# A change to a kernel

A Trainium2 kernel in raw Bass. Each change is traced through the code before it is run; then its result is given, and at the end why.

## The inputs

From the reference program:

~~~python
kernel_name = 'mk_decoder_postln_d1_seqx_r4_6bf86f'
~~~

The reference program's inputs, by name, type and shape:

~~~text
x: float32 [16, 100, 512]
ctx_512: float32 [16, 361, 128]
L0_attn_Wq: float32 [512, 512]
L0_attn_bq: float32 [512]
L0_attn_Wk: float32 [128, 512]
L0_attn_bk: float32 [128]
L0_attn_Wv: float32 [128, 512]
L0_attn_bv: float32 [128]
L0_attn_Wo: float32 [512, 512]
L0_attn_bo: float32 [512]
L0_xattn_Wq: float32 [512, 512]
L0_xattn_Wkv_expand: float32 [1024, 128]
L0_xattn_Wout: float32 [512, 512]
L0_ffn_gate_w: float32 [8, 512]
L0_ffn_expert_w: float32 [8, 512, 512]
L0_ffn_expert_b: float32 [8, 512]
~~~

## The kernel

This version passes the check below. Parts that the changes do not touch are left out, as marked.

~~~python
from contextlib import ExitStack
import concourse.bass as bass
from concourse import mybir
F32 = mybir.dt.float32
F32R = mybir.dt.float32r
U32 = mybir.dt.uint32
ALU = mybir.AluOpType
ACT = mybir.ActivationFunctionType
AX_X = mybir.AxisListType.X
B, T, D, P = 16, 100, 512, 128
KC = D // P
HQ, HKV, HD = 32, 8, 16
J = HQ // HKV
XH, XD = 16, 32
XC = 4
KVW = HKV * HD
QKW = D + KVW
QKVW = D + 2 * KVW
E = 8
EPS = 1e-5
SELF_SCALE = HD ** -0.5
CROSS_SCALE = XD ** -0.5
VPITCH = P + HD
XRECIPS = 6
GB = 4
NG = B // GB
GT = GB * T
LO = 32
def build_decoder(nc, x, xT, ctxT, w_qkv, b_qkv, w_o, b_o, w_xkv, w_xq, w_xo, w_gate, w_exp, b_exp,
                  rope_cos, rope_sin, ident_c, select_c, causal_c, causal_t_c, expert_ids_c, out):
    with ExitStack() as ctx:
        def sb(name, shape, dt=F32, stack=ctx):
            return stack.enter_context(nc.sbuf_tensor(name, shape, dt))
        def sem(name):
            return ctx.enter_context(nc.semaphore(name))
# ... lines 36 to 118 left out
        moe_zeroed = sem("moe_zeroed")
        gate_loaded = sem("gate_loaded")
        ids_loaded = sem("ids_loaded")
        eb_loaded = sem("eb_loaded")
# ... lines 123 to 125 left out
        t2_even = sem("t2_even")
        t2_odd = sem("t2_odd")
        gate_done = sem("gate_done")
        logits_ready = sem("logits_ready")
        top_ready = sem("top_ready")
        top_index = sem("top_index")
        top_step = sem("top_step")
# ... lines 133 to 141 left out
        xg_split = sem("xg_split")
        xg_used = sem("xg_used")
        y_done = sem("y_done")
        summed_t = sem("summed_t")
        yt_done = sem("yt_done")
        ew_high = sem("ew_high")
        ew_split = sem("ew_split")
        fin_stats = sem("fin_stats")
        fin_mom = sem("fin_mom")
        fin_eps = sem("fin_eps")
        fin_rstd = sem("fin_rstd")
        fin_ready = sem("fin_ready")
        qkv_loaded = [sem(f"qkv_loaded{k}") for k in range(4)]
        w_loaded = {n: sem(f"w_loaded_{n}") for n in ("o", "xkv", "xq", "xo")}
        ew_loaded = [sem(f"ew_loaded{e}") for e in range(E)]
        fin_free = [sem(f"fin_free{i}") for i in range(GB)]
        banks = ctx.enter_context(nc.psum_tensor("banks", [P, 8, 512], F32))
        PJ = [banks[:, 0, :], banks[:, 1, :]]
        PT = [banks[:, 2, :], banks[:, 3, :]]
        PU = [banks[:, 4, :], banks[:, 5, :]]
        PO = [banks[:, 6, :], banks[:, 7, :]]
        TB = [banks[:, i, :] for i in (2, 3, 0, 1)]
        PY = [banks[:, 4 + i, :] for i in range(KC)]
        with ExitStack() as same_place:
            def room(name, shape, dt=F32):
                return sb(name, shape, dt, same_place)
            gT = room("gT", [P, NG, GT], F32R)
            gT_hi, gT_lo = gT[0:E], gT[LO:LO + E]
            sumT = room("sumT", [P, KC, GT])
            eb_in = sumT[0:E].rearrange("e c n -> e (c n)")[:, 0:D]
            eb_hi = room("eb_hi", [P, D], F32R)
            eb_lo = room("eb_lo", [P, D], F32R)
            spread = room("spread", [P, E], F32R)
            pick = room("pick", [T, 2, B, E])
            fin = room("fin", [T, GB, D])
            with ExitStack() as same_again:
                xg_in1 = sb("xg_in1", [P, KC, GB, T], F32, same_again)
            xg_lo1 = room("xg_lo1", [P, KC, GB, T], F32R)
        x2_full = sb("x2", [P, B, D])
        x2 = x2_full[0:T]
        w_landing = x2_full[:].rearrange("p b d -> p (b d)")
        ident = sb("ident", [P, P])
        ident_r = sb("ident_r", [P, P], F32R)
        minus_half = sb("minus_half", [T, 1])
        eps_col = sb("eps_col", [T, 1])
        def three_passes(out, a_hi, a_lo, b_hi, b_lo, first=True, last=True):
            nc.tensor.matmul(out, a_hi, b_hi, start=first, stop=False)
            nc.tensor.matmul(out, a_hi, b_lo, start=False, stop=False)
            return nc.tensor.matmul(out, a_lo, b_hi, start=False, stop=last)
        with ExitStack() as attn:
            def asb(name, shape, dt=F32):
                return sb(name, shape, dt, attn)
            weights = [("qkv", w_qkv, KC, QKVW), ("o", w_o, KC, D), ("xkv", w_xkv, 1, 2 * D),
                       ("xq", w_xq, KC, D), ("xo", w_xo, KC, D)]
            w_order = {name: i for i, (name, *_) in enumerate(weights[1:])}
# ... lines 197 to 258 left out
            def chunked(src):
                return src.rearrange("(c p) n -> p c n", p=P)
            def pipeline(eng, step):
                for it in range(3):
                    step(it, True, it >= 1, it >= 2, True)
                with eng.Fori(3, B - 1) as it:
                    step(it, True, True, True, True)
                step(B - 1, True, True, True, False)
                step(B, False, True, True, False)
                step(B + 1, False, False, True, False)
            with nc.Block() as block:
                @block.sync
                def _(sp):
                    def load_weight(n, src):
                        sp.dma_start(landing[n], chunked(src)).then_inc(w_loaded[n], 16)
                    def load_xT(b):
                        sp.wait_ge(x_split, b)
                        sp.dma_start(xT_in[:], xT.rearrange("(c p) (b t) -> b p c t", p=P, t=T)[b])\
                          .then_inc(xT_loaded, 16)
                    def load_xin(b):
                        sp.wait_ge(xres_ready, b)
                        sp.dma_start(xin[:], x[b]).then_inc(xin_loaded, 16)
                    def load_ctx(b):
                        sp.wait_ge(c_split, b)
                        sp.dma_start(cT_in[:], ctxT.rearrange("p (b t) -> b p t", t=T)[b])\
                          .then_inc(ctx_loaded, 16)
                    load_xT(0)
                    for k in range(KC):
                        sp.dma_start(landing["qkv"][:, k], chunked(w_qkv)[:, k]).then_inc(qkv_loaded[k], 16)
                    for dst, src in ((ident, ident_c), (bias_qkv, b_qkv), (cos_t, rope_cos), (sin_t, rope_sin),
                                     (bias_o, b_o), (select_in, select_c), (causal_in, causal_c), (causal_t_in, causal_t_c)):
                        sp.dma_start(dst[:], src).then_inc(const_loaded, 16)
# ... lines 291 to 296 left out
                    def step(it, self_, cross, outp, more):
                        if more:
                            load_xT(it + 1)
                            load_xin(it + 1)
                            load_ctx(it + 1)
                    pipeline(sp, step)
                @block.scalar
                def _(act):
                    def copy(dst, src):
                        return nc.scalar.activation(dst, src, ACT.Copy)
                    def split_weight(n):
                        act.wait_ge(w_loaded[n], 16)
                        copy(w_hi[n][:], landing[n]).then_inc(w_high, 1)
                    def split_x(b):
                        act.wait_ge(xT_loaded, 16 * b + 16)
                        act.wait_ge(kv_done, b)
                        copy(xT_hi[:], xT_in[:]).then_inc(x_high, 1)
                    def copy_kT(b):
                        act.wait_ge(kt_done, b + 1)
                        for strip in range(4):
                            rows = slice(32 * strip, 32 * strip + 32)
                            copy(kT[rows, :, :, strip, :], PO[0][rows, 0:4 * T].rearrange("p (s h t) -> p s h t", s=2, h=2))\
                                .then_inc(kt_read, 1)
                    def high_qk(b):
                        act.wait_ge(roped, b + 1)
                        copy(q_parts[:, :, 0, :], qk[:, 0:D].rearrange("t (h d) -> t h d", d=HD))\
                            .then_inc(q_high, 1)
                        for dup in range(2):
                            copy(k_parts[:, 0, :, dup, :], qk[:, D:QKW].rearrange("t (h d) -> t h d", d=HD))\
                                .then_inc(k_high, 1)
# ... lines 327 to 330 left out
                    act.wait_ge(const_loaded, 16 * 8)
                    copy(ident_r[:], ident[:]).then_inc(const_ready, 1)
                    copy(select[:], select_in[:]).then_inc(const_ready, 1)
                    copy(causal[:], causal_in).then_inc(const_ready, 1)
# ... lines 335 to 338 left out
                    def step(it, self_, cross, outp, more):
                        b, c, y = it, it - 1, it - 2
                        if self_:
                            for n in range(2):
                                act.wait_ge(qt_done, 2 * b + n + 1)
                                copy(qT[:, n], PJ[n][:, 0:4 * T]).then_inc(qt_read, 1)
                        if cross:
                            act.wait_ge(x1t_done, c + 1)
# ... lines 347 to 349 left out
                            act.wait_ge(xv_done, c + 1)
                            copy(xv_wide[:, :, 0:XD], PJ[1][0:T, :].rearrange("t (h d) -> t h d", d=XD))\
                                .then_inc(xv_copied, 1)
                        if self_:
                            act.wait_ge(ctx_loaded, 16 * b + 16)
                            copy(cT_hi[:], cT_in[:]).then_inc(c_high, 1)
                        if isinstance(it, int) and it == 0:
                            for n in ("o", "xkv", "xq"):
                                split_weight(n)
                        if more:
                            split_x(b + 1)
                        if cross:
                            act.wait_ge(xq_done, c + 1)
                            copy(xq_tok[:], PJ[0][0:T, :]).then_inc(xq_copied, 1)
                        if outp:
                            act.wait_ge(cross_norm, 4 * y + 4)
                            copy(oxT_hi[:], oxT[:]).then_inc(oxt_high, 1)
                        if cross:
                            act.wait_ge(xqt_done, c + 1)
                            for strip in range(4):
                                rows = slice(32 * strip, 32 * strip + 32)
                                copy(xqT_hi[rows, :, strip, :], PJ[1][rows, 0:XC * T].rearrange("p (c t) -> p c t", c=XC))\
                                    .then_inc(xqt_high, 1)
                            act.wait_ge(xkt_done, c + 1)
# ... lines 374 to 390 left out
                        if cross:
                            act.wait_ge(mxt_done, c + 1)
                            copy(xmaxT[:], PJ[1][:, 0:XC * T]).then_inc(mxt_read, 1)
                        if isinstance(it, int) and it == 1:
                            split_weight("xo")
                        for i in range(XC):
# ... lines 397 to 401 left out
                            if cross:
                                act.wait_ge(stx_done, 4 * c + i + 1)
                                if self_:
                                    act.wait_ge(pv_done, 8 * b + 4 + i + 1)
                                else:
                                    act.wait_ge(pvx_done, 4 * c + i - 3)
                                nc.scalar.activation(probs[:, i], PU[i % 2][0:T, 0:XC * T], ACT.Exp,
# ... lines 409 to 414 left out
                    def split_x(b):
                        pool.wait_ge(x_high, b + 1)
                        nc.gpsimd.tensor_tensor(xT_lo[:], xT_in[:], xT_hi[:].bitcast(F32), ALU.subtract)\
                            .then_inc(x_split, 1)
# ... lines 419 to 479 left out
                def _(dve):
                    v = nc.vector
                    def low_part(dst, src, hi):
                        return v.tensor_tensor(dst, src, hi.bitcast(F32), ALU.subtract)
                    def split_weight(n):
                        dve.wait_ge(w_high, w_order[n] + 1)
                        low_part(w_lo[n][:], landing[n], w_hi[n][:]).then_inc(w_ready, 1)
# ... lines 487 to 514 left out
                    def low_q(b):
                        dve.wait_ge(q_high, b + 1)
                        low_part(q_parts[:, :, 1, :], qk[:, 0:D].rearrange("t (h d) -> t h d", d=HD),
                                 q_parts[:, :, 0, :]).then_inc(q_split, 1)
                    def cross_reciprocals(half, first, last):
                        cols = slice(first * T, last * T)
                        v.reciprocal(xrecip[:, cols], PT[half][:, cols]).then_inc(xrecip_done, 1)
                    def cross_normalise(i):
                        at = 64 * (i % 2)
                        v.tensor_tensor(oxT[XD * i:XD * i + XD, :], PT[i // 2][at:at + XD, 0:XC * T],
                                        xrecip[at + XD:at + 2 * XD, :], ALU.mult).then_inc(cross_norm, 1)
                    rotate(0, False)
                    low_q(0)
                    def step(it, self_, cross, outp, more):
# ... lines 529 to 555 left out
                        if cross:
                            for strip in range(4):
                                rows = slice(32 * strip, 32 * strip + 32)
                                dve.wait_ge(xqt_high, 4 * c + strip + 1)
                                low_part(xqT_lo[rows, :, strip, :], PJ[1][rows, 0:XC * T].rearrange("p (c t) -> p c t", c=XC),
                                         xqT_hi[rows, :, strip, :]).then_inc(xqt_split, 1)
                            dve.wait_ge(xkt_high, c + 1)
                            low_part(xkT_lo[:], PO[0][:, 0:XC * T].rearrange("p (c t) -> p c t", c=XC), xkT_hi[:])\
                                .then_inc(xkt_split, 1)
                        if outp:
                            dve.wait_ge(wxo_done, y + 1)
                            dve.wait_ge(x1_kept, y + 1)
                            v.tensor_tensor(summed_y[:], PT[0][0:T, :], x1_old[:], ALU.add).then_inc(yres_added, 1)
                            dve.wait_ge(yres_added, y + 1)
                            v.bn_stats(ystats[:], summed_y[:]).then_inc(ystats_done, 1)
                            dve.wait_ge(const_ready, 12)
                            dve.wait_ge(ystats_done, y + 1)
                            v.bn_aggr(ymoments[:], ystats[:]).then_inc(ymom_done, 1)
                        for i in range(XC):
                            if cross:
                                dve.wait_ge(sx_done, 4 * c + i + 1)
                                bank = (PJ[0], PT[1])[i % 2]
                                v.reduce_max(xrow_max[:, i].rearrange("q (h r) -> q h r", h=XC)[:, :, 2], bank[0:T, 0:XC * T].rearrange("q (c k) -> q c k", c=XC),
                                             AX_X).then_inc(sx_max, 1)
                            if i == 1 and outp:
# ... lines 581 to 583 left out
                        if self_:
                            for half in range(2):
# ... lines 586 to 591 left out
                                v.tensor_tensor(oT[64 * half:64 * half + 64, :], PO[half][0:P // 2, 0:J * T], recip[:],
                                                ALU.mult).then_inc(self_norm, 1)
                        if isinstance(it, int) and it == 1:
                            split_weight("xo")
                        if self_:
# ... lines 597 to 609 left out
                        if self_:
# ... lines 611 to 615 left out
                            dve.wait_ge(res_added, b + 1)
                            v.bn_stats(stats[:], summed[:]).then_inc(stats_done, 1)
                            dve.wait_ge(const_ready, 12)
                            dve.wait_ge(stats_done, b + 1)
# ... lines 620 to 634 left out
                    pipeline(dve, step)
                @block.tensor
                def _(pe):
                    mm = nc.tensor.matmul
                    def transposed(bank, tok):
                        for k in range(KC):
                            last = nc.tensor.transpose(bank[:, k * T:(k + 1) * T], tok[:, k * P:(k + 1) * P], ident[0:T, 0:T])
                        return last
                    def project_chunk(out, a_hi, a_lo, n, k, cols=slice(0, D)):
                        return three_passes(out, a_hi[:, k, :], a_lo[:, k, :], w_hi[n][:, k, cols], w_lo[n][:, k, cols],
                                            k == 0, k == KC - 1)
                    def project_qkv(k):
                        last_q = project_chunk(PJ[0][0:T, :], xT_hi, xT_lo, "qkv", k)
                        last_kv = project_chunk(PJ[1][0:T, 0:2 * KVW], xT_hi, xT_lo, "qkv", k, slice(D, QKVW))
                        if k == KC - 1:
                            last_q.then_inc(q_done, 1)
                            last_kv.then_inc(kv_done, 1)
                    def transpose_k(b):
                        pe.wait_ge(k_split, 2 * b + 2)
                        parts = k_parts[:].rearrange("t s h u d -> t (s h u d)")
                        for m in range(4):
                            last = mm(PO[0][:, m * T:(m + 1) * T], parts[:, m * P:(m + 1) * P], ident_r[0:T, 0:T],
                                      start=True, stop=True)
                        last.then_inc(kt_done, 1)
# ... lines 659 to 665 left out
                    def step(it, self_, cross, outp, more):
                        b, c, y = it, it - 1, it - 2
                        if self_:
# ... lines 669 to 671 left out
                            for n in range(2):
                                for m in range(4):
                                    last = mm(PJ[n][:, m * T:(m + 1) * T], parts[:, (4 * n + m) * P:(4 * n + m + 1) * P],
                                              ident_r[0:T, 0:T], start=True, stop=True)
                                last.then_inc(qt_done, 1)
                        if cross:
                            pe.wait_ge(x1_ready, c + 1)
                            transposed(PO[1], x1).then_inc(x1t_done, 1)
                            if isinstance(it, int) and it == 1:
                                pe.wait_ge(w_ready, w_order["xkv"] + 1)
                            pe.wait_ge(c_split, c + 1)
                            three_passes(PU[1][0:T, :], cT_hi[:], cT_lo[:], w_hi["xkv"][:, 0, 0:D], w_lo["xkv"][:, 0, 0:D])\
                                .then_inc(xk_done, 1)
                        for g in range(HKV):
                            if g == 1 and cross:
                                if self_:
                                    pe.wait_ge(qt_read, 2 * b + 2)
                                three_passes(PJ[1][0:T, :], cT_hi[:], cT_lo[:], w_hi["xkv"][:, 0, D:2 * D],
                                             w_lo["xkv"][:, 0, D:2 * D]).then_inc(xv_done, 1)
                                if isinstance(it, int) and it == 1:
                                    pe.wait_ge(w_ready, w_order["xq"] + 1)
                            if self_:
# ... lines 694 to 705 left out
                            if cross and 1 <= g <= KC:
                                if g == 1:
                                    pe.wait_ge(x1t_split, c + 1)
                                last = project_chunk(PJ[0][0:T, :], x1T_hi, x1T_lo, "xq", g - 1)
                                if g == KC:
                                    last.then_inc(xq_done, 1)
                        if cross:
                            pe.wait_ge(xv_copied, c + 1)
                            pe.wait_ge(xq_copied, c + 1)
                            transposed(PJ[1], xq_tok).then_inc(xqt_done, 1)
                            transposed(PO[0], xk_tok).then_inc(xkt_done, 1)
                        if self_:
# ... lines 718 to 721 left out
                        if outp:
                            if isinstance(it, int) and it == 2:
                                pe.wait_ge(w_ready, w_order["xo"] + 1)
                            pe.wait_ge(oxt_split, y + 1)
                            for k in range(KC):
                                last = project_chunk(PT[0][0:T, :], oxT_hi, oxT_lo, "xo", k)
                            last.then_inc(wxo_done, 1)
                        def cross_scores(i):
                            bank = (PJ[0], PT[1])[i % 2]
                            if i >= 2:
                                pe.wait_ge(sx_max, 4 * c + i - 1)
                            mm(bank[0:T, 0:XC * T].rearrange("q (h k) -> q h k", h=XC), ident_r[0:T, 0:T],
                               causal[:].unsqueeze(1).to_broadcast([T, XC, T]), start=True, stop=False)
                            for h in range(XC):
                                last = mm(bank[0:T, h * T:(h + 1) * T], xqT_hi[:, h, i, :], xkT_hi[:, h, :],
                                          start=False, stop=h == XC - 1)
                            last.then_inc(sx_done, 1)
                        def scores_t(g):
                            gh, bank = g // 4, PU[g % 2][0:T, 0:J * T]
                            mm(bank, select[:, g:g + 1].to_broadcast([P, T]), maxT[:], start=True, stop=False)
                            mm(bank, kT[:, 0, gh, g % 4, :], qT[:, gh], start=False, stop=False)
                            mm(bank, kT[:, 1, gh, g % 4, :], qT[:, gh], start=False, stop=True)\
                                .then_inc(st_done, 1)
                        def values(g):
                            pe.wait_ge(exp_done, 8 * b + g + 1)
                            stationary = v_wide[:, g // 4].rearrange("k h n -> k (h n)")[:, (g % 4) * P:(g % 4 + 1) * P]
                            mm(PO[g // 4][:, 0:J * T], stationary, probs[:, g % 4].rearrange("k j q -> k (j q)"),
                               start=(g % 4 == 0), stop=(g % 4 == 3)).then_inc(pv_done, 1)
# ... lines 750 to 762 left out
                        if cross:
                            pe.wait_ge(sx_max, 4 * c + 4)
                            for h in range(4):
                                last = mm(PJ[1][:, h * T:(h + 1) * T], xrow_max[:, h, :], ident_r[0:T, 0:T], start=True, stop=True)
                            last.then_inc(mxt_done, 1)
                        if self_:
# ... lines 769 to 773 left out
                        def cross_scores_t(n):
                            bank = PU[n % 2][0:T, 0:XC * T].rearrange("k (s q) -> k s q", s=4)
                            mm(bank, ident_r[0:T, 0:T], causal_t[:].unsqueeze(1).to_broadcast([T, XC, T]), start=True, stop=False)
                            bank = PU[n % 2][0:T, 0:XC * T]
                            mm(bank, select[:, HKV + n:HKV + n + 1].to_broadcast([P, T]), xmaxT[:], start=False, stop=False)
                            three_passes(bank, xkT_hi[:, n, :], xkT_lo[:, n, :], xqT_hi[:, n], xqT_lo[:, n], False, True)\
                                .then_inc(stx_done, 1)
                        def cross_values(n):
                            pe.wait_ge(expx_done, 4 * c + n + 1)
                            for i in range(4):
                                last = mm(PT[n // 2][64 * (n % 2):64 * (n % 2) + 64, i * T:(i + 1) * T],
                                          xv_wide[:, XC * i + n, :], probs[:, n, i, :], start=True, stop=True)
                            last.then_inc(pvx_done, 1)
# ... lines 787 to 796 left out
                        if self_:
                            if isinstance(it, int) and it == 0:
                                pe.wait_ge(w_ready, w_order["o"] + 1)
                            pe.wait_ge(ot_split, b + 1)
# ... lines 801 to 815 left out
                    pipeline(pe, step)
        x2T = sb("x2T", [P, NG, GB, KC, T])
        ew_hi = [sb(f"ew_hi{e}", [P, KC, D], F32R) for e in range(E)]
        xg_hi = [sb(f"xg_hi{i}", [P, KC, GB, T], F32R) for i in range(2)]
        with ExitStack() as same_place:
            ew_in = [sb(f"ew_in{e}", [P, KC, D], F32, same_place) for e in range(E)]
            xg_in = [sb("xg_in0", [P, KC, GB, T], F32, same_place), xg_in1]
        ew_lo = [sb(f"ew_lo{e}", [P, KC, D], F32R) for e in range(E)]
        xg_lo = [sb("xg_lo0", [P, KC, GB, T], F32R), xg_lo1]
        gate_in = sb("gate_in", [P, KC, E])
        ids = sb("ids", [T, E])
        logits = sb("logits", [T, B, E])
        top = sb("top", [T, B, 8])
        top_at = sb("top_at", [T, B, 8], U32)
        top_atf = sb("top_atf", [T, B, 2])
        diff = sb("diff", [T, B])
        ex = sb("ex", [T, B])
        denom = sb("denom", [T, B])
        share = sb("share", [T, 2, B])
        gates = sb("gates", [T, B, E])
        fstats = sb("fstats", [T, GB, 6])
        fmoments = sb("fmoments", [T, GB, 2])
        fvar = sb("fvar", [T, GB])
        frstd = sb("frstd", [T, GB])
        def groups(eng, group):
            group(0)
            with eng.Fori(1, NG) as tg:
                group(tg)
        with nc.Block() as block:
            @block.sync
            def _(sp):
                def load_expert(e):
                    sp.dma_start(ew_in[e][:], w_exp.rearrange("e (c p) n -> e p c n", p=P)[e])\
                      .then_inc(ew_loaded[e], 16)
                sp.dma_start(gate_in[:], w_gate.rearrange("(c p) e -> p c e", p=P)).then_inc(gate_loaded, 16)
                load_expert(0)
                sp.dma_start(ids[:], expert_ids_c).then_inc(ids_loaded, 16)
                for e in range(1, E):
                    load_expert(e)
                sp.wait_ge(t2_done, B)
                sp.dma_start(eb_in, b_exp).then_inc(eb_loaded, 16)
                with sp.Fori(0, NG) as tg:
                    for i in range(GB):
                        sp.wait_ge(fin_ready, tg * GB + i + 1)
                        sp.dma_start(out[tg * GB + i], fin[:, i, :]).then_inc(fin_free[i], 16)
                for i in range(GB):
                    sp.wait_ge(fin_free[i], 16 * (NG + 1))
            @block.scalar
            def _(act):
                def copy(dst, src):
                    return nc.scalar.activation(dst, src, ACT.Copy)
                def high_expert(e):
                    act.wait_ge(ew_loaded[e], 16)
                    copy(ew_hi[e][:], ew_in[e][:]).then_inc(ew_high, 1)
                def logits_copy(g):
                    act.wait_ge(gate_done, g + 1)
                    copy(logits[:, g * GB:(g + 1) * GB], PT[0][0:T, 0:GB * E].rearrange("t (b e) -> t b e", b=GB))\
                        .then_inc(logits_ready, 1)
                    act.wait_ge(diff_done, g + 1)
                    nc.scalar.activation(ex[:, g * GB:(g + 1) * GB], diff[:, g * GB:(g + 1) * GB], ACT.Exp).then_inc(top_exp, 1)
                def gates_copy(g):
                    act.wait_ge(gt_done, g + 1)
                    copy(gT_hi[:, g], PT[1][0:E, 0:GT]).then_inc(gt_high, 1)
                for b in range(0, B, 2):
                    act.wait_ge(t2_done, b + 1)
                    copy(x2T[:, b // GB, b % GB], TB[b % 4][:, 0:KC * T]).then_inc(t2_even, 1)
                logits_copy(0)
                high_expert(0)
                act.wait_ge(moe_zeroed, 3)
                gates_copy(0)
                high_expert(1)
                def group(tg):
                    for e in range(E):
                        act.wait_ge(scaled, tg * E + e + 1)
                        copy(xg_hi[e % 2][:], xg_in[e % 2][:]).then_inc(xg_high, 1)
                        if isinstance(tg, int):
                            if e % 2 == 0 and 0 < e // 2 < NG:
                                logits_copy(e // 2)
                            if e % 2 == 1 and 0 < e // 2 < NG:
                                gates_copy(e // 2)
                            if e + 2 < E:
                                high_expert(e + 2)
                            if e == 4:
                                act.wait_ge(eb_loaded, 16)
                                copy(eb_hi[0:E], eb_in).then_inc(eb_high, 1)
                                copy(eb_hi[LO:LO + E], eb_in).then_inc(eb_high, 1)
                groups(act, group)
            @block.gpsimd
            def _(pool):
                pool.wait_ge(t2_done, B)
                nc.gpsimd.memset(gT[:].bitcast(F32), 0.0).then_inc(moe_zeroed, 1)
                nc.gpsimd.memset(eb_hi[:].bitcast(F32), 0.0).then_inc(moe_zeroed, 1)
                nc.gpsimd.memset(eb_lo[:].bitcast(F32), 0.0).then_inc(moe_zeroed, 1)
                nc.gpsimd.tensor_tensor(spread[:], ident[:, 0:E], ident[:, LO:LO + E], ALU.add).then_inc(eb_split, 1)
                for i in range(GB):
                    nc.gpsimd.memset(fin[:, i, 0:1], 0.0).then_inc(fin_free[i], 16)
                for e in range(E):
                    pool.wait_ge(ew_high, e + 1)
                    nc.gpsimd.tensor_tensor(ew_lo[e][:], ew_in[e][:], ew_hi[e][:].bitcast(F32), ALU.subtract)\
                        .then_inc(ew_split, 1)
                pool.wait_ge(moe_zeroed, 3)
                pool.wait_ge(eb_high, 2)
                nc.gpsimd.tensor_tensor(eb_lo[0:E], eb_in, eb_hi[0:E].bitcast(F32), ALU.subtract).then_inc(eb_split, 1)
                with pool.Fori(0, NG) as tg:
                    for i in range(GB):
                        pool.wait_ge(fin_mom, tg * GB + i + 1)
                        nc.gpsimd.tensor_tensor(fvar[:, i:i + 1], fmoments[:, i, 1:2], eps_col[:], ALU.add)\
                            .then_inc(fin_eps, 1)
                        pool.wait_ge(fin_eps, tg * GB + i + 1)
                        nc.gpsimd.tensor_tensor(frstd[:, i:i + 1], fvar[:, i:i + 1], minus_half[:], ALU.pow)\
                            .then_inc(fin_rstd, 1)
            @block.vector
            def _(dve):
                v = nc.vector
                def route(g):
                    at = slice(g * GB, (g + 1) * GB)
                    dve.wait_ge(logits_ready, g + 1)
                    for b in range(g * GB, (g + 1) * GB):
                        v.max(top[:, b, :], logits[:, b, :]).then_inc(top_ready, 1)
                    for b in range(g * GB, (g + 1) * GB):
                        dve.wait_ge(top_ready, b + 1)
                        v.max_index(top_at[:, b, :], top[:, b, :], logits[:, b, :]).then_inc(top_index, 1)
                    v.tensor_tensor(diff[:, at], top[:, at, 1], top[:, at, 0], ALU.subtract).then_inc(diff_done, 1)
                    dve.wait_ge(top_index, (g + 1) * GB)
                    v.tensor_copy(top_atf[:, at], top_at[:, at, 0:2]).then_inc(top_step, 1)
                    dve.wait_ge(ids_loaded, 16)
                    dve.wait_ge(top_step, 8 * g + 1)
                    for r in range(2):
                        v.tensor_tensor(pick[:, r, at], ids[:].unsqueeze(1).to_broadcast([T, GB, E]),
                                        top_atf[:, at, r].unsqueeze(2).to_broadcast([T, GB, E]), ALU.is_equal)\
                            .then_inc(top_step, 1)
                    dve.wait_ge(top_exp, g + 1)
                    v.tensor_scalar(denom[:, at], ex[:, at], 1.0, None, ALU.add).then_inc(top_step, 1)
                    dve.wait_ge(top_step, 8 * g + 4)
                    v.reciprocal(share[:, 0, at], denom[:, at]).then_inc(top_step, 1)
                    dve.wait_ge(top_step, 8 * g + 5)
                    v.tensor_tensor(share[:, 1, at], ex[:, at], share[:, 0, at], ALU.mult).then_inc(top_step, 1)
                    dve.wait_ge(top_step, 8 * g + 6)
                    for r in range(2):
                        v.tensor_tensor(pick[:, r, at], pick[:, r, at], share[:, r, at].unsqueeze(2).to_broadcast([T, GB, E]),
                                        ALU.mult).then_inc(top_step, 1)
                    dve.wait_ge(top_step, 8 * g + 8)
                    v.tensor_tensor(gates[:, at], pick[:, 0, at], pick[:, 1, at], ALU.add).then_inc(gates_ready, 1)
                def low_gates(g):
                    dve.wait_ge(gt_high, g + 1)
                    v.tensor_tensor(gT_lo[:, g], PT[1][0:E, 0:GT], gT_hi[:, g].bitcast(F32), ALU.subtract)\
                        .then_inc(gt_split, 1)
                for b in range(1, B, 2):
                    dve.wait_ge(t2_done, b + 1)
                    v.tensor_copy(x2T[:, b // GB, b % GB], TB[b % 4][:, 0:KC * T].rearrange("p (c t) -> p c t", c=KC))\
                        .then_inc(t2_odd, 1)
                route(0)
                low_gates(0)
                def scale(tg, e, fill=False):
                    n, s = tg * E + e, e % 2
                    dve.wait_ge(gb_done, n + 1)
                    if not fill:
                        dve.wait_ge(xg_used, n - 1)
                    v.tensor_tensor(xg_in[s][:], x2T[:, tg].rearrange("p b c t -> p c b t"),
                                    PJ[s][:, 0:GT].rearrange("p (b t) -> p b t", b=GB).unsqueeze(1)
                                    .to_broadcast([P, KC, GB, T]), ALU.mult).then_inc(scaled, 1)
                    dve.wait_ge(xg_high, n + 1)
                    v.tensor_tensor(xg_lo[s][:], xg_in[s][:], xg_hi[s][:].bitcast(F32), ALU.subtract)\
                        .then_inc(xg_split, 1)
                def add_residual(tg):
                    for oc in range(KC):
                        if oc < KC - 1:
                            dve.wait_ge(y_done, tg * (KC - 1) + oc + 1)
                        else:
                            dve.wait_ge(xg_used, tg * E + E)
                        v.tensor_tensor(sumT[:, oc].rearrange("p (b t) -> p b t", b=GB),
                                        PY[oc][:, 0:GT].rearrange("p (b t) -> p b t", b=GB), x2T[:, tg, :, oc, :], ALU.add)\
                            .then_inc(summed_t, 1)
                def normalise(tg, pair):
                    for i in (2 * pair, 2 * pair + 1):
                        dve.wait_ge(yt_done, tg * GB + i + 1)
                        v.bn_stats(fstats[:, i, :], PT[i % 2][0:T, :]).then_inc(fin_stats, 1)
                        dve.wait_ge(const_ready, 12)
                        dve.wait_ge(fin_stats, tg * GB + i + 1)
                        v.bn_aggr(fmoments[:, i, :], fstats[:, i, :]).then_inc(fin_mom, 1)
                    for i in (2 * pair, 2 * pair + 1):
                        dve.wait_ge(fin_rstd, tg * GB + i + 1)
                        dve.wait_ge(fin_free[i], 16 * (tg + 1))
                        v.tensor_scalar(fin[:, i, :], PT[i % 2][0:T, :], fmoments[:, i, 0:1], frstd[:, i:i + 1],
                                        ALU.subtract, ALU.mult).then_inc(fin_ready, 1)
                scale(0, 0, fill=True)
                scale(0, 1, fill=True)
                for e in range(2, E):
                    scale(0, e)
                    if e % 2 == 0 and e // 2 < NG:
                        route(e // 2)
                    if e % 2 == 1 and e // 2 < NG:
                        low_gates(e // 2)
                with dve.Fori(1, NG) as tg:
                    scale(tg, 0)
                    add_residual(tg - 1)
                    for e in range(1, E):
                        scale(tg, e)
                        if e == 2:
                            normalise(tg - 1, 0)
                        if e == 5:
                            normalise(tg - 1, 1)
                add_residual(NG - 1)
                normalise(NG - 1, 0)
                normalise(NG - 1, 1)
            @block.tensor
            def _(pe):
                mm = nc.tensor.matmul
                def gate_logits(g):
                    for b in range(g * GB, (g + 1) * GB):
                        for k in range(KC):
                            last = mm(PT[0][0:T, (b % GB) * E:(b % GB) * E + E], x2T[:, g, b % GB, k, :], gate_in[:, k, :],
                                      start=k == 0, stop=k == KC - 1)
                    last.then_inc(gate_done, 1)
                def transpose_gates(g):
                    pe.wait_ge(gates_ready, g + 1)
                    for i in range(GB):
                        last = nc.tensor.transpose(PT[1][0:E, i * T:(i + 1) * T], gates[:, g * GB + i, :], ident[0:T, 0:T])
                    last.then_inc(gt_done, 1)
                for b in range(B):
                    if b >= 4:
                        if b % 2 == 0:
                            pe.wait_ge(t2_even, (b - 4) // 2 + 1)
                        else:
                            pe.wait_ge(t2_odd, (b - 4) // 2 + 1)
                    for k in range(KC):
                        last = nc.tensor.transpose(TB[b % 4][:, k * T:(k + 1) * T], x2[:, b, k * P:(k + 1) * P], ident[0:T, 0:T])
                    last.then_inc(t2_done, 1)
                pe.wait_ge(gate_loaded, 16)
                pe.wait_ge(t2_even, B // 2)
                pe.wait_ge(t2_odd, B // 2)
                gate_logits(0)
                transpose_gates(0)
                pe.wait_ge(eb_split, 1)
                def spread_gates(tg, e, fill=False):
                    if not fill:
                        pe.wait_ge(scaled, tg * E + e - 1)
                    mm(PJ[e % 2][:, 0:GT], spread[:, e:e + 1].to_broadcast([P, P]), gT[:, tg], start=True, stop=True)\
                        .then_inc(gb_done, 1)
                def expert(tg, e):
                    pe.wait_ge(xg_split, tg * E + e + 1)
                    first = isinstance(tg, int) and tg == 0
                    if first:
                        pe.wait_ge(ew_split, e + 1)
                    for oc in range(KC):
                        cols, acc = slice(oc * P, (oc + 1) * P), PY[oc][:, 0:GT]
                        if e == 0 and not first:
                            pe.wait_ge(summed_t, (tg - 1) * KC + oc + 1)
                        if e == E - 1:
                            if first and oc == 0:
                                pe.wait_ge(eb_split, 2)
                            mm(acc, eb_hi[:, cols], gT[:, tg], start=False, stop=False)
                            mm(acc, eb_lo[:, cols], gT[:, tg], start=False, stop=False)
                        for k in range(KC):
                            last = three_passes(acc, ew_hi[e][:, k, cols], ew_lo[e][:, k, cols], xg_hi[e % 2][:, k], xg_lo[e % 2][:, k],
                                                e == 0 and k == 0, e == E - 1 and k == KC - 1)
                        if oc == KC - 1:
                            last.then_inc(xg_used, 1)
                        elif e == E - 1:
                            last.then_inc(y_done, 1)
                def back(tg, pair):
                    for i in (2 * pair, 2 * pair + 1):
                        if pair == 0:
                            pe.wait_ge(summed_t, tg * KC + KC)
                        else:
                            pe.wait_ge(fin_ready, tg * GB + i - 1)
                        for k in range(KC):
                            last = nc.tensor.transpose(PT[i % 2][0:T, k * P:(k + 1) * P], sumT[:, k, i * T:(i + 1) * T], ident[:])
                        last.then_inc(yt_done, 1)
                pe.wait_ge(gt_split, 1)
                spread_gates(0, 0, fill=True)
                for e in range(E):
                    if e + 1 < E:
                        spread_gates(0, e + 1, fill=e == 0)
                    else:
                        spread_gates(1, 0)
                    expert(0, e)
                    if e % 2 == 0 and 0 < e // 2 < NG:
                        transpose_gates(e // 2)
                    if e % 2 == 0 and e // 2 + 1 < NG:
                        gate_logits(e // 2 + 1)
                pe.wait_ge(gt_split, NG)
                with pe.Fori(1, NG - 1) as tg:
                    for e in range(E):
                        if e + 1 < E:
                            spread_gates(tg, e + 1)
                        else:
                            spread_gates(tg + 1, 0)
                        expert(tg, e)
# ... lines 1105 to 1108 left out
                for e in range(E):
                    if e + 1 < E:
                        spread_gates(NG - 1, e + 1)
                    expert(NG - 1, e)
                    if e == 0:
                        back(NG - 2, 0)
                    if e == 3:
                        back(NG - 2, 1)
                back(NG - 1, 0)
                back(NG - 1, 1)
def kernel(x, ctx_512, L0_attn_Wq, L0_attn_bq, L0_attn_Wk, L0_attn_bk, L0_attn_Wv, L0_attn_bv, L0_attn_Wo, L0_attn_bo,
           L0_xattn_Wq, L0_xattn_Wkv_expand, L0_xattn_Wout, L0_ffn_gate_w, L0_ffn_expert_w, L0_ffn_expert_b):
# ... lines 1121 to 1123 left out
    def q_order(w):
        return w.reshape(2, 4, J, HD, -1).transpose(0, 2, 1, 3, 4).reshape(D, -1)
    def x_order(w):
        return w.reshape(4, XC, XD, -1).transpose(1, 0, 2, 3).reshape(D, -1)
    def rows(v):
        return np.broadcast_to(np.asarray(v)[None, :], (T, v.shape[0]))
    x, ctx = np.asarray(x), np.asarray(ctx_512)
    wq, bq = q_order(np.asarray(L0_attn_Wq)), q_order(np.asarray(L0_attn_bq)[:, None])[:, 0]
# ... lines 1132 to 1141 left out
    arrays = {
# ... lines 1143 to 1156 left out
        "rope_sin": np.concatenate([-sin, sin], 1),
        "ident": np.eye(P, dtype=np.float32),
        "select": select,
        "causal": causal,
# ... lines 1161 to 1165 left out
    args = [nc.dram_tensor(k, v.shape, mybir.dt.from_np(v.dtype), kind="ExternalInput").ap() for k, v in arrays.items()]
    args.append(nc.dram_tensor("out", (B, T, D), F32, kind="ExternalOutput").ap())
    build_decoder(nc, *args)
    r = run_bass_kernel_spmd(nc, [arrays], core_ids=[0])
    return r.results[0]["out"]
~~~

## The check

Each version is built for the chip and then run in the instruction-level simulator with its race detector on. The run must end, and the outputs must be finite and agree with the reference within bounds. A version can fail by a data race, a semaphore race, a deadlock, NaN or inf, wrong values, a read of memory that it has not written, or a refusal by the build. The simulator fills memory that was never written with NaN and refuses most reads of bytes that still belong to an earlier tile. The race detector takes semaphore waits and drains, with what follows from them, as order. Queue order serves between TensorE's matmuls and transposes, except in the row-tile case below; on another engine it does not order a compute instruction's write after an earlier compute instruction's read, whatever the distance. It also counts as data races, when nothing orders them, two engines on one PSUM bank and 32-partition quadrant, reads included; two matmuls from different row tiles of one tiling mode into one bank and quadrant; and two Pool instructions in which different Q7 cores both read or both write the same 16 partitions, the cores being counted from each operand's start partition. A wait on an engine's compute instruction covers its earlier compute instructions. Most reads of SBUF or PSUM bytes last written under another tensor's name are refused, padding included.

## Change 1, to the kernel above

~~~diff
--- before.py
+++ after.py
@@ -160,11 +160,12 @@
         PT = [banks[:, 2, :], banks[:, 3, :]]
         PU = [banks[:, 4, :], banks[:, 5, :]]
         PO = [banks[:, 6, :], banks[:, 7, :]]
-        TB = [banks[:, i, :] for i in (2, 3, 0, 1)]
         PY = [banks[:, 4 + i, :] for i in range(KC)]
+        TB = PY
         with ExitStack() as same_place:
             def room(name, shape, dt=F32):
                 return sb(name, shape, dt, same_place)
+            pick = room("pick", [T, 2, B, E])
             gT = room("gT", [P, NG, GT], F32R)
             gT_hi, gT_lo = gT[0:E], gT[LO:LO + E]
             sumT = room("sumT", [P, KC, GT])
@@ -172,7 +173,6 @@
             eb_hi = room("eb_hi", [P, D], F32R)
             eb_lo = room("eb_lo", [P, D], F32R)
             spread = room("spread", [P, E], F32R)
-            pick = room("pick", [T, 2, B, E])
             fin = room("fin", [T, GB, D])
             with ExitStack() as same_again:
                 xg_in1 = sb("xg_in1", [P, KC, GB, T], F32, same_again)
@@ -837,6 +837,10 @@
         fmoments = sb("fmoments", [T, GB, 2])
         fvar = sb("fvar", [T, GB])
         frstd = sb("frstd", [T, GB])
+        def last_group(tg):
+            return isinstance(tg, int) and tg == NG - 1
+        def back_bank(tg):
+            return PT + PJ if last_group(tg) else PT + PT
         def groups(eng, group):
             group(0)
             with eng.Fori(1, NG) as tg:
@@ -871,6 +875,7 @@
                     act.wait_ge(gate_done, g + 1)
                     copy(logits[:, g * GB:(g + 1) * GB], PT[0][0:T, 0:GB * E].rearrange("t (b e) -> t b e", b=GB))\
                         .then_inc(logits_ready, 1)
+                def top_exps(g):
                     act.wait_ge(diff_done, g + 1)
                     nc.scalar.activation(ex[:, g * GB:(g + 1) * GB], diff[:, g * GB:(g + 1) * GB], ACT.Exp).then_inc(top_exp, 1)
                 def gates_copy(g):
@@ -879,7 +884,10 @@
                 for b in range(0, B, 2):
                     act.wait_ge(t2_done, b + 1)
                     copy(x2T[:, b // GB, b % GB], TB[b % 4][:, 0:KC * T]).then_inc(t2_even, 1)
-                logits_copy(0)
+                    if b == GB:
+                        logits_copy(0)
+                    if b == GB + 2:
+                        top_exps(0)
                 high_expert(0)
                 act.wait_ge(moe_zeroed, 3)
                 gates_copy(0)
@@ -891,6 +899,7 @@
                         if isinstance(tg, int):
                             if e % 2 == 0 and 0 < e // 2 < NG:
                                 logits_copy(e // 2)
+                                top_exps(e // 2)
                             if e % 2 == 1 and 0 < e // 2 < NG:
                                 gates_copy(e // 2)
                             if e + 2 < E:
@@ -964,7 +973,8 @@
                     dve.wait_ge(t2_done, b + 1)
                     v.tensor_copy(x2T[:, b // GB, b % GB], TB[b % 4][:, 0:KC * T].rearrange("p (c t) -> p c t", c=KC))\
                         .then_inc(t2_odd, 1)
-                route(0)
+                    if b == GB + 1:
+                        route(0)
                 low_gates(0)
                 def scale(tg, e, fill=False):
                     n, s = tg * E + e, e % 2
@@ -987,16 +997,17 @@
                                         PY[oc][:, 0:GT].rearrange("p (b t) -> p b t", b=GB), x2T[:, tg, :, oc, :], ALU.add)\
                             .then_inc(summed_t, 1)
                 def normalise(tg, pair):
+                    bank = back_bank(tg)
                     for i in (2 * pair, 2 * pair + 1):
                         dve.wait_ge(yt_done, tg * GB + i + 1)
-                        v.bn_stats(fstats[:, i, :], PT[i % 2][0:T, :]).then_inc(fin_stats, 1)
+                        v.bn_stats(fstats[:, i, :], bank[i][0:T, :]).then_inc(fin_stats, 1)
                         dve.wait_ge(const_ready, 12)
                         dve.wait_ge(fin_stats, tg * GB + i + 1)
                         v.bn_aggr(fmoments[:, i, :], fstats[:, i, :]).then_inc(fin_mom, 1)
                     for i in (2 * pair, 2 * pair + 1):
                         dve.wait_ge(fin_rstd, tg * GB + i + 1)
                         dve.wait_ge(fin_free[i], 16 * (tg + 1))
-                        v.tensor_scalar(fin[:, i, :], PT[i % 2][0:T, :], fmoments[:, i, 0:1], frstd[:, i:i + 1],
+                        v.tensor_scalar(fin[:, i, :], bank[i][0:T, :], fmoments[:, i, 0:1], frstd[:, i:i + 1],
                                         ALU.subtract, ALU.mult).then_inc(fin_ready, 1)
                 scale(0, 0, fill=True)
                 scale(0, 1, fill=True)
@@ -1038,14 +1049,16 @@
                             pe.wait_ge(t2_even, (b - 4) // 2 + 1)
                         else:
                             pe.wait_ge(t2_odd, (b - 4) // 2 + 1)
+                    if b == GB + 2:
+                        pe.wait_ge(gate_loaded, 16)
+                        pe.wait_ge(t2_odd, GB // 2)
+                        gate_logits(0)
                     for k in range(KC):
                         last = nc.tensor.transpose(TB[b % 4][:, k * T:(k + 1) * T], x2[:, b, k * P:(k + 1) * P], ident[0:T, 0:T])
                     last.then_inc(t2_done, 1)
-                pe.wait_ge(gate_loaded, 16)
+                transpose_gates(0)
                 pe.wait_ge(t2_even, B // 2)
                 pe.wait_ge(t2_odd, B // 2)
-                gate_logits(0)
-                transpose_gates(0)
                 pe.wait_ge(eb_split, 1)
                 def spread_gates(tg, e, fill=False):
                     if not fill:
@@ -1075,12 +1088,12 @@
                             last.then_inc(y_done, 1)
                 def back(tg, pair):
                     for i in (2 * pair, 2 * pair + 1):
-                        if pair == 0:
+                        if pair == 0 or last_group(tg):
                             pe.wait_ge(summed_t, tg * KC + KC)
                         else:
                             pe.wait_ge(fin_ready, tg * GB + i - 1)
                         for k in range(KC):
-                            last = nc.tensor.transpose(PT[i % 2][0:T, k * P:(k + 1) * P], sumT[:, k, i * T:(i + 1) * T], ident[:])
+                            last = nc.tensor.transpose(back_bank(tg)[i][0:T, k * P:(k + 1) * P], sumT[:, k, i * T:(i + 1) * T], ident[:])
                         last.then_inc(yt_done, 1)
                 pe.wait_ge(gt_split, 1)
                 spread_gates(0, 0, fill=True)
~~~

### Trace

1. The hunks in order.
 - `TB` goes from banks 2, 3, 0, 1 to `PY`, banks 4 to 7. `pick` becomes the first room of `same_place`.
 - `last_group` and `back_bank` are new: `PT + PJ` for group 3, `PT + PT` otherwise.
 - ACT: the Exp is split out as `top_exps`. `logits_copy(0)` runs after even copy b=4, `top_exps(0)` after b=6. In `group`, both are called together.
 - DVE: `route(0)` runs after odd copy b=5. `normalise` reads `bank[i]`.
 - PE: `gate_logits(0)` runs before the transposes of b=6, and `transpose_gates(0)` before the final t2 waits.
 - PE: `back` writes `back_bank(tg)[i]`, and for the last group waits only on `summed_t`.

2. `TB = PY` stands after `PY` is assigned, so the name exists. The transposes fill `[P, 400]` of banks 4 to 7. Trips 0 to 3 take those banks once. b=4 rewrites bank 4 after `t2_even >= 1`, b=5 bank 5 after `t2_odd >= 1`, and b=15 bank 7 after `t2_odd >= 6`, which is the copy of b=11. Each reader matches: ACT has even b, DVE odd b. No bank is touched by two engines at once.

3. Can the first expert meet an unread bank 4 to 7? `pe.wait_ge(t2_even, B // 2)` and `pe.wait_ge(t2_odd, B // 2)` still stand before `spread_gates` and `expert(0, 0)`. All 16 copies are therefore done. The expert's first matmul per bank has start set through `e == 0 and k == 0`, so bits left by transposes are cleared. This closes.

4. The room layout matters because `x2_full` is allocated after `same_place` closes, so it takes the rooms' bytes. Per partition: pick 1024, gT 6400, sumT 6400, eb_hi 2048, eb_lo 2048, spread 32, fin 8192, xg_in1/xg_lo1 6400, in total 32544. x2 has 16 * 512 * 4 = 32768. The sum is the same as before, only the order changes. `pick` now covers bytes 0 to 1023, inside `x2[:, 0, 0:256]`.

5. Does `route(0)` write `pick` over live x2 bytes? DVE has passed `dve.wait_ge(t2_done, b + 1)` with b=5, so t2_done is at least 6. Batch 0 was read by the transposes that gave t2_done 1. Batches 6 to 15 start at byte 12288 of x2, far beyond pick. No later instruction reads `x2[:, 0]`; `gate_logits` and the residual use `x2T`. `pick` is written by `is_equal` for both r over columns `at` before the multiply reads it, and the multiply waits `top_step`. The bytes read under the name `pick` are thus last written under that name.

6. The shifted rooms (gT at 1024 and on) are written by Pool after `pool.wait_ge(t2_done, B)`. ACT's write of `gT_hi` stands behind `act.wait_ge(moe_zeroed, 3)`, and DVE's `gT_lo` behind `gt_high`. `fin` and `sumT` are written later still. None of them overlaps pick.

7. Inputs of the early `gate_logits(0)`: it reads `x2T[:, 0, 0..3]`. At b=6 PE waits `t2_even >= (6-4)//2+1 = 2`, which is copies 0 and 2. Then it waits `t2_odd >= GB // 2 = 2`, copies 1 and 3, and `gate_loaded >= 16`. All four batches and the weights are present. Output goes to bank 2, columns 0 to 31, which is not a TB bank any more.

8. Is there a cycle in the interleaved waits?
 - PE issues b=0..5 with t2_even 1 and t2_odd 1 at most, so t2_done reaches 6.
 - ACT copies 0, 2, 4 and then waits `gate_done >= 1`. DVE copies 1, 3, 5 and waits `logits_ready >= 1`.
 - PE at b=6 has its 2 and 2, so gate_done becomes 1. ACT copies the logits and DVE enters route.
 - PE transposes b=6 (t2_done 7) and b=7 with t2_odd 2. b=8 needs t2_even 3, and b=9 needs t2_odd 3; both copies precede the stalls.
 - ACT copies b=6 after t2_done 7, then waits `diff_done >= 1`. DVE produces diff without needing the Exp.
 - ACT gives top_exp 1 and DVE finishes route. b=10 needs t2_even 4, already given. b=11 needs t2_odd 4, given after route.
 - `ids` comes from an SP DMA issued before any SP wait.
 The chain runs forward to b=15.

9. After the loop, PE's `transpose_gates(0)` waits `gates_ready >= 1`, which `route(0)` gives without anything later from PE. It writes bank 3, which is idle. ACT reads it at `gt_done >= 1`; DVE's `low_gates(0)` follows `gt_high`. The next writer of bank 3 is `transpose_gates(1)` after expert(0, 2), past `pe.wait_ge(gt_split, 1)`. The next writer of bank 2 is `gate_logits(1)`, past `gates_ready 1` and hence past the logits copy.

10. Semaphore counts: per route, `top_step` rises by 1 + 2 + 1 + 1 + 1 + 2 = 8, unchanged. `top_exps(e // 2)` follows `logits_copy(e // 2)` directly in `group`, so that order is the same as before. `diff_done` and `top_exp` each have one incrementing engine.

11. `back_bank` in loops: DVE calls `normalise(tg - 1, ...)` with a loop value, not an int, over groups 0 to 2, giving `PT + PT`; this is the old `i % 2`. PE calls `back(NG - 2, ...)` with int 2, also `PT + PT`. After the loops, both engines use int 3 and `PT + PJ`. The calls in PE's Fori are left out, but its range stops at tg=2, so they could not need group 3.

12. For group 3, i=2 and 3 go to banks 0 and 1 after `summed_t >= 16`. Question: can DVE still be reading PJ in `scale(3, 7)`? That read precedes `add_residual(3)` in the DVE queue. A wait on an engine's compute instruction covers its earlier compute instructions, so `summed_t` 16 orders it. The last PE writer of PJ, `spread_gates(3, 7)`, is an earlier matmul on the same engine, with full K=128.

13. The dropped `fin_ready` wait for i=2, 3 of group 3 guarded PT against reuse; these transposes no longer write PT. DVE reading banks 2 and 3 beside PE writing 0 and 1 is on different banks, so no `PSUM_COLLISION` of the Trainium skill's "PSUM — Partial Sum Buffer". PT for i=0, 1 is free too: `normalise(2, 1)` at e=5 precedes the adds behind `summed_t` 16.

14. `bn_stats` on `PJ[..][0:T, :]` reads 512 columns. Four transposes of 128 columns fill all of them on rows 0 to 99. `yt_done` reaches 13, 14, 15, 16 in PE order against waits `12 + i + 1`. `sumT` is not rewritten after group 3. `fin_free[i] >= 64` is met by Pool's memset and three stores, as before.

15. Forecast: nothing found fails. The riskiest new access is the early write of `pick` over x2, closed by `dve.wait_ge(t2_done, b + 1)` at b=5; next is PJ reuse in the tail, closed by `pe.wait_ge(summed_t, tg * KC + KC)`. The residual risk is in the left-out lines and in the simulator's view of aliased bytes.

Verdict before the run: it passes the check (chance of passing: 91 in 100).

### Result

The version passed the check.

## Why change 1 passed

A near version failed with a data race:

~~~text
RaceCondition: Single-core race (core 0)
WRITE(pick) without proper synchronization with prior op READ(x2) which is PE instruction #3538, but this WRITE is only synchronized with PE instructions through #3528.
Prior Instruction I-3424 :  PE Matmult out=[dt.float32@banks_set+2148:[[4096, 128], [1, 100]]] in=[dt.float32@ident_set:[[128, 100], [1, 100]], dt.float32@x2_set+4224:[[8192, 100], [1, 128]]] start_tensor_calc=True stop_tensor_calc=True is_transpose=True tile_size=(128, 128) tile_position=(0, 0) 
[cut]
~~~

From that version to this one:

~~~diff
--- before.py
+++ after.py
@@ -166,4 +166,5 @@
             def room(name, shape, dt=F32):
                 return sb(name, shape, dt, same_place)
+            pick = room("pick", [T, 2, B, E])
             gT = room("gT", [P, NG, GT], F32R)
             gT_hi, gT_lo = gT[0:E], gT[LO:LO + E]
@@ -173,5 +174,4 @@
             eb_lo = room("eb_lo", [P, D], F32R)
             spread = room("spread", [P, E], F32R)
-            pick = room("pick", [T, 2, B, E])
             fin = room("fin", [T, GB, D])
             with ExitStack() as same_again:
~~~

`route(0)` now runs on VectorE after the odd copy of b=5, while PE is still transposing x2, and `pick` shares bytes with x2. PE order reaches that write only through `dve.wait_ge(t2_done, b + 1)` (6) and, through `logits_ready` and `gate_done`, the end of `gate_logits(0)`, issued just before the b=6 transposes. So batches 0 to 5 are safe to overwrite and batches 6 to 15 are not.

The line that keeps it right is `pick = room("pick", [T, 2, B, E])` placed first: pick lies on bytes 0 to 1023, inside batch 0.

In the near version pick follows gT, sumT, eb_hi, eb_lo and spread: 6400 + 6400 + 2048 + 2048 + 32 = 16928 bytes, element 4232, inside batch 8. The message names the read `x2_set+4224` = 8 * 512 + 128, batch 8, k=1, elements 4224 to 4351. The r=0 `is_equal` of `route(0)` would write elements 4232 to 4263, so it is likely the named write. The gap from #3528 to #3538 fits four transposes of b=6, four of b=7 and two of b=8.

The deciding rule, that only waits and drains, with what follows from them, order a VectorE write after a PE read, comes from the check's statement and the message.

On a chip. No chip run of this version is shown, and a pass in the simulator leaves that open.

The trace in hindsight. The forecast was right. Step 5 decided it, with the layout from step 4: `t2_done` at 6 covers batch 0, and batches 6 to 15 start at byte 12288, above pick's last byte 1023. Step 6 is inexact on `sumT`: SP first writes its bytes as `eb_in`, behind its own `sp.wait_ge(t2_done, B)` and not ordered after Pool's memsets, which is still after the last read of x2. The layout sum 32544, the `top_step` total 8, the `t2_odd` value 6 at b=15 and the `fin_free` value 64 all recount. Step 11 touches the left-out lines of PE's loop, but the range `Fori(1, NG - 1)` ends at 2, so its claim does not depend on them. The pass settles, for the simulator, the doubt in step 15 about aliased bytes and left-out lines.

To carry over. When work is moved earlier while a buffer sharing its bytes is still being read, compute the byte offset of each early-written tensor inside that buffer and compare the part it covers with the reads that the waits have already ordered.
